# A change to a kernel

A Trainium2 kernel in raw Bass. Each change is traced through the code before it is run; then its result is given, and at the end why.

## The inputs

The reference program's inputs, by name, type and shape:

~~~text
x: float32 [128, 32, 128]
itok_B_0_8: int32 [128]
itok_B_0_2: int32 [128]
L0_cond_W1: float32 [10, 128, 32]
L0_cond_b1: float32 [10, 32]
L0_cond_W2: float32 [10, 32, 128]
L0_cond_b2: float32 [10, 128]
L0_cond_gamma: float32 [10, 128]
L0_cond_beta: float32 [10, 128]
L0_ffn_w_gate: float32 [512, 128]
L0_ffn_w_up: float32 [512, 128]
L0_ffn_w_down: float32 [128, 512]
L1_cond_wi: float32 [5, 128, 512]
L1_cond_wo: float32 [5, 512, 128]
L1_cond_swi: float32 [2, 128, 512]
L1_cond_swo: float32 [2, 512, 128]
L1_cond_g1: float32 [384, 128]
L1_cond_g2: float32 [128, 3]
L1_ffn_ln1_g: float32 [128]
L1_ffn_ln1_b: float32 [128]
L1_ffn_w_qkv: float32 [128, 384]
L1_ffn_b_qkv: float32 [384]
L1_ffn_w_o: float32 [128, 128]
L1_ffn_b_o: float32 [128]
L1_ffn_ln2_g: float32 [128]
L1_ffn_ln2_b: float32 [128]
L1_ffn_gate_w: float32 [128, 8]
L1_ffn_gate_b: float32 [8]
L1_ffn_W1: float32 [8, 128, 512]
L1_ffn_b1: float32 [8, 512]
L1_ffn_W2: float32 [8, 512, 128]
L1_ffn_b2: float32 [8, 128]
~~~

## The kernel

This version passes the check below. Parts that the changes do not touch are left out, as marked.

~~~python
from contextlib import ExitStack
import numpy as np
import concourse.bass as bass
from concourse import mybir
F32 = mybir.dt.float32
F32R = mybir.dt.float32r
BF16 = mybir.dt.bfloat16
I32 = mybir.dt.int32
ALU = mybir.AluOpType
ACT = mybir.ActivationFunctionType
AX = mybir.AxisListType.X
P = 128
# ... lines 13 to 15 left out
LA = LANG * AD
INNER = 512
TYPES, NSH = 5, 2
# ... lines 19 to 24 left out
W = SB * D
# ... lines 26 to 38 left out
B_WO = TYPES * KF
# ... lines 40 to 49 left out
def adaln_ffn_moe_kernel(nc, a, out):
# ... lines 51 to 66 left out
    with ctx:
# ... lines 68 to 81 left out
        with ExitStack() as cond:
            cwp = sb("cwp", [P, CB, 2, D], F32R, cond)
            with ExitStack() as layer0:
                w1 = sb("w1", [P, LA], stack=layer0)
                w2 = sb("w2a", [P, 3, D], stack=layer0)
# ... lines 87 to 94 left out
                KT = [(0, P), (P, P), (2 * P, LA - 2 * P)]
# ... lines 96 to 98 left out
                setup(nc, a, sb, pb, sem, x1, ident, tri, ones, hmask, type_slot, type_of_tile, xs_dram,
                      w1, w2, bias1, tab, lang1h, gb, wgq, wuq, wdq, wsc, KT, zero, x_loaded, w_loaded, rows_cleared)
                layer_zero(nc, a, sb, pb, sem, x1, ident, w1, w2, bias1, tab, lang1h, gb, KT, wgq, wuq, wdq, wsc,
# ... lines 102 to 109 left out
        biases = (sb("b1", [P, E * FF]), sb("b2", [P, E * D]), sb("ln2", [P, 2]), sb("w2", [P, E * FF]))
# ... lines 111 to 122 left out
        eng.wait_ge(signal, value)
def rolled(eng, step, tiles, unroll, drain, tail=1, head=1):
    for t in range(head * unroll):
        step(t // unroll, t, t % unroll)
    rounds = tiles // unroll
    with eng.Fori(head, rounds - tail) as n:
        for c in range(unroll):
            step(n, unroll * n + c, c)
    for t in range(tiles - tail * unroll, tiles + drain):
        step(t // unroll, t, t % unroll)
def behind(n, t, c, lag, unroll):
    return n + (c - lag) // unroll, t - lag, (c - lag) % unroll
def within(t, tiles):
    return not isinstance(t, int) or 0 <= t < tiles
def setup(nc, a, sb, pb, sem, x1, ident, tri, ones, hmask, type_slot, type_of_tile, xs_dram,
          w1, w2, bias1, tab, lang1h, gb, wgq, wuq, wdq, wsc, KT, zero, x_loaded, w_loaded, rows_cleared):
    with ExitStack() as st:
        braw = sb("s_braw", [P, LA], stack=st)
        traw = sb("s_traw", [P, 3, D], stack=st)
        bhi = sb("s_bhi", [2 * LO, LA], F32R, st)
        thi = sb("s_thi", [2 * LO, 3, D], F32R, st)
        ids = sb("s_ids", [2 * LO, B], I32, st)
        idf = sb("s_idf", [2 * LO, B], stack=st)
        ty = sb("s_ty", [P, 1], I32, st)
        tyf = sb("s_tyf", [P, 1], stack=st)
        consts = sb("s_consts", [P, 3 * P + HG + 1 + TYPES + S + TT], stack=st)
        ffw = sb("s_ffw", [P, 3, INNER], stack=st)
        tot = sb("s_tot", [P, 3], stack=st)
        msc = sb("s_msc", [P, 3], stack=st)
        inv = sb("s_inv", [P, 3], stack=st)
        rnd = sb("s_rnd", [P, 3, INNER], stack=st)
        t1h = sb("s_t1h", [P, TYPES], stack=st)
        cnt = sb("s_cnt", [P, TYPES], stack=st)
        cnti = sb("s_cnti", [P, TYPES], I32, st)
        cnts = sb("s_cnts", [P, TYPES], I32, st)
        padf = sb("s_padf", [P, TYPES], stack=st)
        endt = sb("s_endt", [P, TYPES], stack=st)
        offs = sb("s_offs", [P, TYPES], stack=st)
        slot = sb("s_slot", [P, TYPES], stack=st)
        slotw = sb("s_slotw", [P, TYPES], stack=st)
        slot1 = sb("s_slot1", [P, 1], stack=st)
        row1 = sb("s_row1", [P, 1], stack=st)
        tslot = sb("s_tslot", [P, S], stack=st)
        past = sb("s_past", [1, TYPES - 1, TT], stack=st)
        totile = sb("s_totile", [1, TT], stack=st)
        ps = pb("s_ps", [P, 512], stack=st)
        ps2 = pb("s_ps2", [P, 512], stack=st)
        ps3 = pb("s_ps3", [P, 512], stack=st)
        ps4 = pb("s_ps4", [P, 512], stack=st)
        ld_ty = sem("ld_ty", st)
        ld_t, ld_f, ld_c = (sem(n, st) for n in ("ld_t", "ld_f", "ld_c"))
        cleared, diag, sums, means, tabs, ranks, ty1h, step, gbd = (
            sem("s_" + n, st) for n in
            ("cleared", "diag", "sums", "means", "tabs", "ranks", "ty1h", "step", "gbd"))
        C_I, C_T, C_1, C_H, C_M, C_P, C_S, C_J = np.cumsum([0, P, P, P, HG, 1, TYPES, S]).tolist()
        with nc.Block() as block:
            @block.sync
            def _(sp):
                sp.dma_start(consts[:], a["consts"]).then_inc(ld_c, 16)
                sp.dma_start(x1[:, 0:SB, :], a["x"][:, 0:SB, :]).then_inc(x_loaded[0], 16)
                sp.dma_start(w1[:], a["W1"]).then_inc(w_loaded, 16)
                for k, (o, n) in enumerate(KT):
                    sp.dma_start(w2[0:n, k, :], a["W2"][o:o + n, :]).then_inc(w_loaded, 16)
                for n, name in enumerate(("w_gate", "w_up", "w_down")):
                    sp.dma_start(ffw[:, n, :], a[name]).then_inc(ld_f, 16)
                sp.wait_ge(cleared, 1)
                sp.dma_start(xs_dram.rearrange("(p j) d -> p j d", p=P), zero[:, None, :].to_broadcast([P, TT, D]))\
                    .then_inc(rows_cleared, 16)
            @block.scalar
            def _(act):
                act.dma_start(ty[:], a["types"]).then_inc(ld_ty, 16)
                act.dma_start(ids[:], a["langs"].to_broadcast([2 * LO, B])).then_inc(ld_t, 16)
                act.wait_ge(cleared, 2)
                for r in (0, LO):
                    act.dma_start(braw[r:r + LANG, :], a["b1"].to_broadcast([LANG, LA])).then_inc(ld_t, 16)
                    act.dma_start(traw[r:r + LANG, :, :], a["tab"]).then_inc(ld_t, 16)
                for q in range(1, NB):
                    act.dma_start(x1[:, q * SB:(q + 1) * SB, :], a["x"][:, q * SB:(q + 1) * SB, :])\
                       .then_inc(x_loaded[q], 16)
            @block.gpsimd
            def _(pool):
                pool.memset(zero[:], 0.0).then_inc(cleared, 1)
                pool.memset(braw[:], 0.0)
                pool.memset(traw[:], 0.0).then_inc(cleared, 1)
                pool.wait_ge(ld_t, 16 * 5)
                for n, r in enumerate((0, LO)):
                    v = braw[r:r + LO, :].rearrange("p (l c) -> p l c", l=LANG)
                    pool.affine_select(out=v, in_=v, compare_op=ALU.is_equal, fill=OFF if n == 0 else 0.0, base=0,
                                       pattern=[[-1, LANG], [0, AD]], channel_multiplier=1).then_inc(diag, 1)
                    pool.wait_ge(diag, n + 1)
            @block.vector
            def _(dve):
                done = [0]
                def link(ins):
# ... lines 217 to 222 stand in the diff
                nc.vector.tensor_copy(hmask[:], consts[:, C_H:C_M])
                link(nc.vector.tensor_copy(ones[:], consts[:, C_1:C_H]))
                dve.wait_ge(ld_ty, 16)
                link(nc.vector.tensor_copy(tyf[:], ty[:]))
                nc.vector.tensor_scalar(t1h[:], consts[:, C_P:C_S], tyf[:, 0:1], None, ALU.is_equal).then_inc(ty1h, 1)
                dve.wait_ge(ranks, 1)
                link(nc.vector.tensor_scalar(cnt[:], ps2[:, 0:TYPES], float(BT - 1), None, ALU.add))
                link(nc.vector.tensor_copy(cnti[:], cnt[:]))
                link(nc.vector.tensor_scalar(cnts[:], cnti[:], 2, 2, ALU.logical_shift_right, ALU.logical_shift_left))
                link(nc.vector.tensor_copy(padf[:], cnts[:]))
                link(nc.vector.tensor_copy(endt[:, 0:1], padf[:, 0:1]))
                for n in range(1, TYPES):
                    link(nc.vector.tensor_tensor(endt[:, n:n + 1], endt[:, n - 1:n], padf[:, n:n + 1], ALU.add))
                link(nc.vector.tensor_tensor(offs[:], endt[:], padf[:], ALU.subtract))
                link(nc.vector.tensor_tensor(slot[:], offs[:], ps3[:, 0:TYPES], ALU.add))
                link(nc.vector.tensor_tensor(slotw[:], slot[:], t1h[:], ALU.mult))
                link(nc.vector.tensor_reduce(slot1[:], slotw[:], AX, ALU.add))
                link(nc.vector.tensor_scalar(row1[:], slot1[:], float(S), None, ALU.mult))
                link(nc.vector.tensor_scalar(tslot[:], consts[:, C_S:C_J], row1[:, 0:1], None, ALU.add))
                nc.vector.tensor_copy(type_slot[:], tslot[:])
                lines = [1, TYPES - 1, TT]
                link(nc.vector.tensor_tensor(past[:], consts[0:1, None, C_J:C_J + TT].to_broadcast(lines),
                                             endt[0:1, 0:TYPES - 1, None].to_broadcast(lines), ALU.is_ge))
                link(nc.vector.tensor_reduce(totile[0:1, :], past[0:1, :, :].rearrange("p n j -> p j n"), AX, ALU.add))
                link(nc.vector.tensor_copy(type_of_tile[0:1, :], totile[0:1, :]))
                dve.wait_ge(ld_t, 16 * 5)
                link(nc.vector.tensor_copy(idf[:], ids[:]))
                nc.vector.tensor_scalar(lang1h[0:2 * LO, :], idf[:], consts[0:2 * LO, C_M:C_P], None, ALU.is_equal)
                nc.vector.tensor_copy(thi[:], traw[0:2 * LO])
                nc.vector.tensor_copy(tab[2 * LO:P], traw[2 * LO:P])
                nc.vector.tensor_copy(bias1[2 * LO:P, :], braw[2 * LO:P, :])
                nc.vector.tensor_copy(lang1h[2 * LO:P, :], braw[2 * LO:P, 0:B])
                dve.wait_ge(diag, 2)
                link(nc.vector.tensor_copy(bhi[:], braw[0:2 * LO, :]))
                nc.vector.tensor_copy(tab[0:LO], thi[0:LO].bitcast(F32))
                nc.vector.tensor_copy(bias1[0:LO, :], bhi[0:LO, :].bitcast(F32))
                nc.vector.tensor_tensor(tab[LO:2 * LO], traw[LO:2 * LO], thi[LO:2 * LO].bitcast(F32), ALU.subtract)
                nc.vector.tensor_tensor(bias1[LO:2 * LO, :], braw[LO:2 * LO, :], bhi[LO:2 * LO, :].bitcast(F32),
                                        ALU.subtract).then_inc(tabs, 1)
                dve.wait_ge(ld_f, 16 * 3)
                nc.vector.tensor_reduce(tot[:], ffw[:], AX, ALU.add, apply_absolute_value=True).then_inc(sums, 1)
                dve.wait_ge(means, 1)
                link(nc.vector.tensor_scalar(msc[:], ps[:, 0:3], 1.0 / (D * INNER), 1e-5, ALU.mult, ALU.max))
                link(nc.vector.tensor_scalar(wsc[:], msc[:], 1.0 / 127.0, None, ALU.mult))
                link(nc.vector.reciprocal(inv[:], msc[:]))
                for n in range(3):
                    link(nc.vector.tensor_scalar(rnd[:, n, :], ffw[:, n, :], inv[:, n:n + 1], MAGIC, ALU.mult, ALU.add))
                link(nc.vector.tensor_scalar(rnd[:], rnd[:], MAGIC - 1.0, MAGIC + 1.0, ALU.max, ALU.min))
                for n, q in enumerate((wgq[:], wuq[:], wdq[:].rearrange("p k d -> p (k d)"))):
                    link(nc.vector.tensor_scalar(q, rnd[:, n, :], MAGIC, None, ALU.subtract))
                dve.wait_ge(gbd, 1)
                link(nc.vector.tensor_copy(gb[:], ps4[:, 0:2 * D].rearrange("p (n d) -> p n d", n=2)))
            @block.tensor
            def _(pe):
                pe.wait_ge(ty1h, 1)
                nc.tensor.matmul(ps2[:, 0:TYPES], ones[:], t1h[:], start=True, stop=True)
                nc.tensor.matmul(ps3[:, 0:TYPES], tri[:], t1h[:], start=True, stop=True).then_inc(ranks, 1)
                pe.wait_ge(tabs, 1)
                nc.tensor.matmul(ps4[:, 0:2 * D], lang1h[:], tab[:, 0:2, :], start=True, stop=True).then_inc(gbd, 1)
                pe.wait_ge(sums, 1)
                nc.tensor.matmul(ps[:, 0:3], ones[:], tot[:], start=True, stop=True).then_inc(means, 1)
def layer_zero(nc, a, sb, pb, sem, x1, ident, w1, w2, bias1, tab, lang1h, gb, KT, wgq, wuq, wdq, wsc,
               type_slot, xs_dram, cwp, x_loaded, w_loaded, rows_cleared):
    NK = len(KT)
    NP2 = S // 2
    FIRST, LAST = -4, NB
    with ExitStack() as st:
        xT = sb("l_xT", [P, 2, W], stack=st)
        hid = sb("l_hid", [P, 2, 3, W], stack=st)
        aT = sb("l_aT", [P, W], stack=st)
        y = sb("l_y", [P, 2, SB, D], stack=st)
        bs = sb("l_bs", [P, SB, 6], stack=st)
        mv = sb("l_mv", [P, SB, 2], stack=st)
        ve = sb("l_ve", [P, SB], stack=st)
        rs = sb("l_rs", [P, 2, SB], stack=st)
        off = sb("l_off", [P, 2, SB], stack=st)
        half = sb("l_half", [P, SB], stack=st)
        nm = sb("l_nm", [P, 2, SB, D], stack=st)
        ng = sb("l_ng", [P, SB, D], stack=st)
        nrm = sb("l_nrm", [P, 2, SB, D], stack=st)
        amx = sb("l_amx", [P, SB], stack=st)
        sc = sb("l_sc", [P, SB], stack=st)
        qs = sb("l_qs", [P, SB], stack=st)
        sg = sb("l_sg", [P, 2, SB], stack=st)
        su = sb("l_su", [P, 2, SB], stack=st)
        xq = sb("l_xq", [P, SB, D], stack=st)
        xqT = sb("l_xqT", [P, 2, W], BF16, st)
        g = sb("l_g", [P, 2, INNER], stack=st)
        m = sb("l_m", [P, 2, 2, INNER], stack=st)
        mq = sb("l_mq", [P, 2, INNER], stack=st)
        mqT = sb("l_mqT", [P, 2, INNER], BF16, st)
        magic = sb("l_magic", [P, 1], stack=st)
        am2 = sb("l_am2", [P, 2], stack=st)
        sc2 = sb("l_sc2", [P, 2], stack=st)
        qs2 = sb("l_qs2", [P, 2, 2], stack=st)
        sd = sb("l_sd", [P, 2, 2], stack=st)
        raw = sb("l_raw", [P, 2, CHB, D], stack=st)
        turns = pb("l_turns", [P, SB, D], stack=st)
        pz = [pb(f"l_pz{n}", [P, W], stack=st) for n in range(2)]
        pa = pb("l_pa", [P, W], stack=st)
        pg = pb("l_pg", [P, INNER], stack=st)
        pu = pb("l_pu", [P, INNER], stack=st)
        pm = pb("l_pm", [P, INNER], stack=st)
        po = pb("l_po", [P, 2, D], stack=st)
        raw_loaded = [sem(f"l_raw_loaded{q}", st) for q in range(2)]
# ... lines 328 to 339 stand in the diff
            return 0 <= p < NP2
        with nc.Block() as block:
            @block.tensor
            def _(pe):
                turns_free = [None]
                pa_free = [None]
                def turn_x(b):
                    pe.wait_ge(x_loaded[b], 16)
                    if turns_free[0]:
                        pe.wait_ge(*turns_free[0])
                    after(pe, z_made, NK * (b - 1))
                    for u in range(SB):
                        last = nc.tensor.transpose(turns[:, u, :], x1[:, b * SB + u, :], ident[:])
                    last.then_inc(x_turned, 1)
                    turns_free[0] = (xT_made, b + 1)
                def first(b, k):
                    o, m_ = KT[k]
                    pe.wait_ge(xT_made, b + 1)
                    after(pe, hid_made, NK * b + k - 1)
                    z = pz[(NK * b + k) % 2]
                    nc.tensor.matmul(z[0:m_, :], w1[:, o:o + m_], xT[:, b % 2], start=True, stop=False)
                    nc.tensor.matmul(z[0:m_, :], bias1[:, o:o + m_], lang1h[:, None, :].to_broadcast([P, SB, B]),
                                     start=False, stop=True).then_inc(z_made, 1)
                def second(b):
                    pe.wait_ge(hid_made, NK * b + NK)
                    if pa_free[0]:
# ... lines 366 to 373 stand in the diff
                def turn_back(b):
                    pe.wait_ge(aT_made, b + 1)
                    if turns_free[0]:
                        pe.wait_ge(*turns_free[0])
                    for u in range(SB):
                        last = nc.tensor.transpose(turns[:, u, :], aT[:, u * B:(u + 1) * B], ident[:])
                    last.then_inc(a_turned, 1)
                    turns_free[0] = (y_made, b + 1)
                def turn_rows(b):
                    pe.wait_ge(xq_made, b + 1)
                    if turns_free[0]:
                        pe.wait_ge(*turns_free[0])
                    for u in range(SB):
                        last = nc.tensor.transpose(turns[:, u, :], xq[:, u, :], ident[:])
                    last.then_inc(xq_turned, 1)
                    turns_free[0] = (xqT_made, b + 1)
                def up(p, n):
                    s = 2 * p + n
                    b, c = s // SB, slice((s % SB) * D, (s % SB + 1) * D)
                    pe.wait_ge(xqT_made, b + 1)
                    after(pe, g_made, s)
                    nc.tensor.matmul(pg[:], xqT[:, b % 2, c], wgq[:], start=True, stop=True).then_inc(g_prod, 1)
                    after(pe, m_made, s)
                    nc.tensor.matmul(pu[:], xqT[:, b % 2, c], wuq[:], start=True, stop=True).then_inc(u_prod, 1)
                def turn_inner(p):
                    for n, dst in enumerate((pm, pa)):
                        pe.wait_ge(mq_made, 2 * p + n + 1)
                        if n == 0:
                            after(pe, mqT_made, 2 * p - 1)
                        elif pa_free[0]:
                            pe.wait_ge(*pa_free[0])
                        for k in range(KF):
                            last = nc.tensor.transpose(dst[:, k * P:(k + 1) * P], mq[:, n, k * P:(k + 1) * P], ident[:])
                        last.then_inc(m_turned, 1)
                    pa_free[0] = (mqT_made, 2 * p + 2)
                def down(p):
                    pe.wait_ge(mqT_made, 2 * p + 2)
                    after(pe, x1_made, p)
                    for n in range(2):
                        for k in range(KF):
                            last = nc.tensor.matmul(po[:, n, :], mqT[:, n, k * P:(k + 1) * P], wdq[:, k, :],
# ... lines 415 to 420 stand in the diff
                    if block_ok(i + 2):
                        second(i + 2)
                    if block_ok(i):
                        up(2 * i, 1)
                    if pair_ok(2 * i - 1):
                        turn_inner(2 * i - 1)
                    if block_ok(i + 2):
                        turn_back(i + 2)
                    if block_ok(i + 3):
                        first(i + 3, 0)
                    if pair_ok(2 * i - 1):
                        down(2 * i - 1)
                    if block_ok(i):
                        up(2 * i + 1, 0)
                    if block_ok(i + 3):
                        first(i + 3, 1)
                    if block_ok(i + 1):
                        turn_rows(i + 1)
                    if block_ok(i):
                        up(2 * i + 1, 1)
                        turn_inner(2 * i)
                    if block_ok(i + 3):
                        first(i + 3, 2)
                    if block_ok(i):
                        down(2 * i)
                    if block_ok(i + 4):
                        turn_x(i + 4)
            @block.scalar
            def _(act):
                def turned(b):
                    act.wait_ge(x_turned, b + 1)
                    after(act, z_made, NK * (b - 1))
                    act.activation(xT[:, b % 2], turns[:].rearrange("p u d -> p (u d)"), ACT.Copy).then_inc(xT_made, 1)
                def hidden(b, k):
                    m_ = KT[k][1]
                    act.wait_ge(z_made, NK * b + k + 1)
                    after(act, a_made, b - 1)
                    act.activation(hid[0:m_, b % 2, k, :], pz[(NK * b + k) % 2][0:m_, :], ACT.Relu).then_inc(hid_made, 1)
                def sums(b):
                    act.wait_ge(a_made, b + 1)
                    after(act, a_turned, b)
                    act.activation(aT[:], pa[:], ACT.Copy).then_inc(aT_made, 1)
                def normalise(b):
                    act.wait_ge(off_made, b + 1)
                    after(act, ng_made, b - 1)
                    for u in range(SB):
                        last = act.activation(nm[:, b % 2, u, :], y[:, b % 2, u, :], ACT.Identity,
                                              bias=off[:, b % 2, u:u + 1], scale=rs[:, b % 2, u:u + 1])
                    last.then_inc(nm_made, 1)
                def rows_turned(b):
                    act.wait_ge(xq_turned, b + 1)
                    after(act, u_prod, SB * (b - 1))
                    act.activation(xqT[:, b % 2, :], turns[:].rearrange("p u d -> p (u d)"), ACT.Copy, bias=-MAGIC)\
                       .then_inc(xqT_made, 1)
                def gate(p, n):
                    s = 2 * p + n
                    act.wait_ge(g_prod, s + 1)
                    after(act, m_made, s - 1)
                    act.activation(g[:, n, :], pg[:], ACT.Silu, scale=sg[:, (s // SB) % 2, s % SB:s % SB + 1])\
                       .then_inc(g_made, 1)
                def quantise(p):
                    act.wait_ge(qs2_made, p + 1)
                    after(act, m_turned, 2 * p)
                    for n in range(2):
                        act.activation(mq[:, n, :], m[:, p % 2, n, :], ACT.Identity, bias=magic[:],
                                       scale=qs2[:, p % 2, n:n + 1]).then_inc(mq_made, 1)
                def inner_turned(p):
                    for n, src in enumerate((pm, pa)):
                        act.wait_ge(m_turned, 2 * p + n + 1)
                        if n == 0:
                            after(act, o_made, p)
                        act.activation(mqT[:, n, :], src[:], ACT.Copy, bias=-MAGIC).then_inc(mqT_made, 1)
                act.wait_ge(magic_made, 1)
                for i in range(FIRST, LAST + 1):
                    if block_ok(i):
                        gate(2 * i, 0)
                    if pair_ok(2 * i - 1):
                        quantise(2 * i - 1)
                    if block_ok(i + 2):
                        sums(i + 2)
                    if block_ok(i):
                        gate(2 * i, 1)
                    if pair_ok(2 * i - 1):
                        inner_turned(2 * i - 1)
                    if block_ok(i + 3):
                        hidden(i + 3, 0)
                    if block_ok(i):
                        gate(2 * i + 1, 0)
                        quantise(2 * i)
                    if block_ok(i + 3):
                        hidden(i + 3, 1)
                    if block_ok(i + 1):
                        rows_turned(i + 1)
                    if block_ok(i + 2):
                        normalise(i + 2)
                    if block_ok(i):
                        gate(2 * i + 1, 1)
                        inner_turned(2 * i)
                    if block_ok(i + 3):
                        hidden(i + 3, 2)
                    if block_ok(i + 4):
                        turned(i + 4)
            @block.vector
            def _(dve):
                def residual(b):
                    dve.wait_ge(a_turned, b + 1)
                    after(dve, nm_made, b - 1)
                    nc.vector.tensor_tensor(y[:, b % 2], turns[:], x1[:, b * SB:(b + 1) * SB, :], ALU.add).then_inc(y_made, 1)
                def statistics(b):
                    dve.wait_ge(y_made, b + 1)
                    for u in range(SB):
                        last = nc.vector.bn_stats(bs[:, u, :], y[:, b % 2, u, :])
                    last.then_inc(stats, 1)
                    dve.wait_ge(stats, b + 1)
                    for u in range(SB):
                        last = nc.vector.bn_aggr(mv[:, u, :], bs[:, u, :])
                    last.then_inc(mv_made, 1)
                    dve.wait_ge(mv_made, b + 1)
                    after(dve, rs_made, b)
                    nc.vector.tensor_scalar(ve[:], mv[:, :, 1], EPS, None, ALU.add).then_inc(ve_made, 1)
                def offset(b):
                    dve.wait_ge(rs_made, b + 1)
                    nc.vector.scalar_tensor_tensor(off[:, b % 2], mv[:, :, 0], -1.0, rs[:, b % 2], ALU.mult, ALU.mult)\
                        .then_inc(off_made, 1)
                def rows(b):
                    dve.wait_ge(nrm_made, b + 1)
                    nc.vector.tensor_reduce(amx[:], nrm[:, b % 2], AX, ALU.max, apply_absolute_value=True).then_inc(amx_made, 1)
                    dve.wait_ge(amx_made, b + 1)
                    nc.vector.tensor_scalar(sc[:], amx[:], 1e-5, 1.0 / 127.0, ALU.max, ALU.mult).then_inc(sc_made, 1)
                    dve.wait_ge(sc_made, b + 1)
                    nc.vector.reciprocal(qs[:], sc[:]).then_inc(qs_made, 1)
                    after(dve, g_made, SB * (b - 1))
                    nc.vector.tensor_scalar(sg[:, b % 2], sc[:], wsc[:, 0:1], 127.0, ALU.mult, ALU.mult)
                    nc.vector.tensor_scalar(su[:, b % 2], sc[:], wsc[:, 1:2], 127.0, ALU.mult, ALU.mult)
                    dve.wait_ge(qs_made, b + 1)
                    after(dve, xq_turned, b)
                    for u in range(SB):
                        last = nc.vector.tensor_scalar(xq[:, u, :], nrm[:, b % 2, u, :], qs[:, u:u + 1], MAGIC,
                                                       ALU.mult, ALU.add)
                    last.then_inc(xq_made, 1)
                def inner(p, n):
                    s = 2 * p + n
                    dve.wait_ge(g_made, s + 1)
                    dve.wait_ge(u_prod, s + 1)
                    after(dve, mq_made, 2 * (p - 1))
                    nc.vector.scalar_tensor_tensor(m[:, p % 2, n, :], pu[:], su[:, (s // SB) % 2, s % SB:s % SB + 1],
                                                   g[:, n, :], ALU.mult, ALU.mult).then_inc(m_made, 1)
                def scales(p):
                    dve.wait_ge(m_made, 2 * p + 2)
                    nc.vector.tensor_reduce(am2[:], m[:, p % 2], AX, ALU.max, apply_absolute_value=True).then_inc(am_made, 1)
                    dve.wait_ge(am_made, p + 1)
                    nc.vector.tensor_scalar(sc2[:], am2[:], 1e-5, 1.0 / 127.0, ALU.max, ALU.mult).then_inc(sc2_made, 1)
                    dve.wait_ge(sc2_made, p + 1)
                    nc.vector.reciprocal(qs2[:, p % 2, :], sc2[:]).then_inc(qs2_made, 1)
                    nc.vector.tensor_scalar(sd[:, p % 2, :], sc2[:], wsc[:, 2:3], 127.0, ALU.mult, ALU.mult)
                def outer(p):
                    dve.wait_ge(o_made, p + 1)
                    for n in range(2):
# ... lines 579 to 584 stand in the diff
                        inner(2 * i, 0)
                        inner(2 * i, 1)
                        scales(2 * i)
                    if block_ok(i + 2):
                        residual(i + 2)
                        statistics(i + 2)
                    if pair_ok(2 * i - 1):
                        outer(2 * i - 1)
                    if block_ok(i + 1):
                        rows(i + 1)
                    if block_ok(i + 2):
                        offset(i + 2)
                    if block_ok(i):
                        inner(2 * i + 1, 0)
                        inner(2 * i + 1, 1)
                        scales(2 * i + 1)
                        outer(2 * i)
            @block.sync
            def _(sp):
                for n in range(CB // CHB):
                    if n >= 2:
                        sp.wait_ge(parted, 2 * n - 2)
                    sp.dma_start(raw[:, n % 2, :], a["cw"][:, n * CHB:(n + 1) * CHB, :]).then_inc(raw_loaded[n % 2], 16)
            @block.gpsimd
            def _(pool):
                def root(b):
                    pool.wait_ge(ve_made, b + 1)
                    after(pool, nm_made, b - 1)
                    pool.tensor_tensor(rs[:, b % 2], ve[:], half[:], ALU.pow).then_inc(rs_made, 1)
                def scale(b):
                    pool.wait_ge(nm_made, b + 1)
                    pool.tensor_tensor(ng[:], nm[:, b % 2], gb[:, 0:1, :].to_broadcast([P, SB, D]), ALU.mult)\
                        .then_inc(ng_made, 1)
                    pool.wait_ge(ng_made, b + 1)
                    after(pool, xq_made, b - 1)
                    pool.tensor_tensor(nrm[:, b % 2], ng[:], gb[:, 1:2, :].to_broadcast([P, SB, D]), ALU.add)\
                        .then_inc(nrm_made, 1)
                def part(n):
                    c = slice(n * CHB, (n + 1) * CHB)
                    pool.wait_ge(raw_loaded[n % 2], 16 * (n // 2 + 1))
                    pool.tensor_copy(cwp[:, c, 0], raw[:, n % 2]).then_inc(parted, 1)
                    pool.wait_ge(parted, 2 * n + 1)
                    pool.tensor_tensor(cwp[:, c, 1], raw[:, n % 2], cwp[:, c, 0].bitcast(F32), ALU.subtract)\
                        .then_inc(parted, 1)
                def scatter(p):
                    pool.wait_ge(x1_made, p + 1)
                    for s in (2 * p, 2 * p + 1):
                        pool.indirect_dma_start(xs_dram, bass.IndirectOffsetOnAxis(ap=type_slot[:, s:s + 1], axis=0),
                                                x1[:, s, :], None).then_inc(sent, 16)
                pool.memset(half[:], -0.5).then_inc(halfed, 1)
                pool.wait_ge(halfed, 1)
                pool.wait_ge(rows_cleared, 16)
                for i in range(FIRST, LAST + 1):
                    if block_ok(i + 2):
                        root(i + 2)
                    if pair_ok(2 * i - 2):
                        scatter(2 * i - 2)
                    if block_ok(i + 2):
                        scale(i + 2)
                    if pair_ok(2 * i - 1):
                        scatter(2 * i - 1)
                    if 0 <= i - FIRST < CB // CHB:
                        part(i - FIRST)
                pool.wait_ge(sent, 16 * S)
def typed_experts(nc, sb, pb, sem, ident, type_of_tile, xs_dram, eo_dram, cwp):
    U, R = TILE_UNROLL, 3
    with ExitStack() as st:
        xs = sb("e_xs", [P, U, D], stack=st)
        xh = sb("e_xh", [P, 2, P], F32R, st)
        xl = sb("e_xl", [P, 2, P], F32R, st)
        r = sb("e_r", [P, 2, FF], stack=st)
        hh = sb("e_hh", [P, 2, FF], F32R, st)
        hl = sb("e_hl", [P, 2, FF], F32R, st)
        yl = sb("e_yl", [P, 2, D], stack=st)
        y = sb("e_y", [P, R, D], stack=st)
        pT = [pb(f"e_pT{q}", [P, 512], stack=st) for q in range(2)]
        pz = [pb(f"e_pz{q}", [P, FF], stack=st) for q in range(2)]
        pt = [pb(f"e_pt{q}", [P, FF], stack=st) for q in range(2)]
        py = [pb(f"e_py{q}", [P, 4, D], stack=st) for q in range(2)]
        w1, w2 = (cwp[:, n * B_WO:(n + 1) * B_WO].rearrange("p (e k) w d -> p e k w d", e=TYPES) for n in range(2))
        loaded = [sem(f"e_loaded{q}", st) for q in range(U)]
        stored = [sem(f"e_stored{q}", st) for q in range(R)]
        x_turned, xh_made, xl_made, z_made, r_made, r_turned, hh_made, hl_made, y_summed, yl_made, y_made = (
            sem("e_" + n, st) for n in ("x_turned", "xh_made", "xl_made", "z_made", "r_made", "r_turned", "hh_made",
                                        "hl_made", "y_summed", "yl_made", "y_made"))
        with nc.Block() as block:
            @block.sync
            def _(sp):
                for q in range(U):
                    sp.dma_start(xs[:, q], xs_dram[q * P:(q + 1) * P, :]).then_inc(loaded[q], 16)
                def step(n, t, c):
                    if within(t + U, TT):
                        sp.wait_ge(x_turned, t + 1)
                        sp.dma_start(xs[:, c], xs_dram[bass.ds((t + U) * P, P), :]).then_inc(loaded[c], 16)
                    if within(t - 3, TT):
                        sp.wait_ge(y_made, t - 2)
                        sp.dma_start(eo_dram[bass.ds((t - 3) * P, P), :], y[:, (c - 3) % R]).then_inc(stored[(c - 3) % R], 16)
                rolled(sp, step, TT, U, 3)
                for q in range(R):
                    sp.wait_ge(stored[q], 16 * (TT // R))
            @block.tensor
            def _(pe):
                held = {}
                def weights_of(t, place):
                    if place not in held:
                        held[place] = pe.value_load(type_of_tile[0:1, bass.ds(t, 1)], min_val=0, max_val=TYPES - 1)
                    return held[place]
                def turn(n, t, c):
                    q = c % 2
                    pe.wait_ge(loaded[c], 16 * n + 16)
                    nc.tensor.transpose(pT[q][:, 0:P], xs[:, c], ident[:]).then_inc(x_turned, 1)
                def first(n, t, c):
                    q = c % 2
                    e = weights_of(t, c)
                    pe.wait_ge(xl_made, t + 1)
                    wh, wl = (w1[:, bass.ds(e, 1), :, n_, :].rearrange("p o k d -> p (o k) d") for n_ in range(2))
                    nc.tensor.matmul(pz[q][:], xh[:, q], wh, start=True, stop=False)
                    nc.tensor.matmul(pz[q][:], xh[:, q], wl, start=False, stop=False)
                    nc.tensor.matmul(pz[q][:], xl[:, q], wh, start=False, stop=True).then_inc(z_made, 1)
                def turn_hidden(n, t, c):
                    q = c % 2
                    pe.wait_ge(r_made, t + 1)
                    for k in range(KF):
                        last = nc.tensor.transpose(pt[q][:, k * P:(k + 1) * P], r[:, q, k * P:(k + 1) * P], ident[:])
                    last.then_inc(r_turned, 1)
                def second(n, t, c, place):
                    q = c % 2
                    e = weights_of(t, place)
                    pe.wait_ge(hl_made, t + 1)
                    after(pe, y_made, t - 1)
                    for k in range(KF):
                        w = w2[:, bass.ds(e, 1), k]
# ... lines 717 to 793 left out
def shared_experts(nc, a, sb, pb, sem, x1, ident, type_slot, eo_dram, qkv_dram, cwp, cres):
    with ExitStack() as st:
# ... lines 796 to 841 left out
        py = pb("c_py", [P, W], stack=st)
        pb_ = pb("c_pb", [P, SB, D], stack=st)
        pq = [pb(f"c_pq{n}", [P, W], stack=st) for n in range(2)]
        names = ("w_loaded wg_made wh_made wl_made bias_made bias_step bias_summed xb_made x_turned xh_made xl_made "
                 "z_made hh_made hl_made y_summed yT_made y_turned rows_made eo_loaded c_made stats mv_made ve_made "
                 "rs_made nm_made n_turned nh_made nl_made qkv_summed qkv_made qkv_stored halfed g_turned g_high g_low "
                 "g_z gh_made gl_made g_summed gT_made g_first gr_made g_second gate_step ge_made wgt_made").split()
        s_ = {n: sem("c_" + n, st) for n in names}
        (w_loaded, wg_made, wh_made, wl_made, bias_made, bias_step, bias_summed, xb_made, x_turned, xh_made, xl_made,
         z_made, hh_made, hl_made, y_summed, yT_made, y_turned, rows_made, eo_loaded, c_made, stats, mv_made, ve_made,
         rs_made, nm_made, n_turned, nh_made, nl_made, qkv_summed, qkv_made, qkv_stored, halfed, g_turned, g_high,
         g_low, g_z, gh_made, gl_made, g_summed, gT_made, g_first, gr_made, g_second, gate_step, ge_made,
         wgt_made) = (s_[n] for n in names)
# ... lines 855 to 858 left out
        with nc.Block() as block:
# ... lines 860 to 870 left out
            def _(pool):
                def gather(i):
# ... lines 873 to 876 left out
                    carry(pool, halfed)
# ... lines 878 to 886 left out
                pool.memset(half[:], -0.5).then_inc(halfed, 1)
# ... lines 888 to 1141 left out
def attention(nc, a, sb, pb, sem, ident, hmask, qkv_dram, att_dram, mwp):
# ... lines 1143 to 1148 left out
    with ExitStack() as st:
# ... lines 1150 to 1173 left out
        names = ("w_loaded qk_loaded grouped turned qs_made ks_made scored mx_made sub_made p_made ri_made "
                 "hones_made p_turned ptT_made vs_made o_summed oT_made w_summed att_made high low").split()
        s_ = {n: sem("t_" + n, st) for n in names}
        (w_loaded, qk_loaded, grouped, turned, qs_made, ks_made, scored, mx_made, sub_made, p_made, ri_made,
         hones_made, p_turned, ptT_made, vs_made, o_summed, oT_made, w_summed, att_made, high, low) = (s_[n] for n in names)
# ... lines 1179 to 1188 left out
        with nc.Block() as block:
# ... lines 1190 to 1241 left out
            def _(pe):
                def turn_qk(n):
# ... lines 1244 to 1246 left out
                    for w, dst in enumerate((pq, pk)):
# ... lines 1248 to 1387 left out
def second_norm(nc, a, sb, pb, sem, ident, ones, tri, x1, cres, att_dram, rows_dram, expert_of_tile,
                row_of_tile, row_low, row_high, biases):
    with ExitStack() as st:
# ... lines 1391 to 1399 left out
        b1, b2, gbc, w2 = biases
# ... lines 1401 to 1419 left out
        both = sb("d_both", [P, SB, E], BF16, st)
# ... lines 1421 to 1440 left out
        names = ("w_loaded x2_made x1_made stats mv_made ve_made rs_made nm_made h_turned hT_made copied "
                 "summed l_made halfed offs_made bias_summed gate_made dl_made ex_made totals prefix tagged "
                 "end_step late_loaded topped found chosen ranked picked placed w1_step weighed slotted none_made "
                 "ended tail_sent wide_made ids_made trash_made").split()
        s_ = {n: sem("d_" + n, st) for n in names}
        (w_loaded, x2_made, x1_made, stats, mv_made, ve_made, rs_made, nm_made, h_turned, hT_made, copied, summed,
         l_made, halfed, offs_made, bias_summed, gate_made, dl_made, ex_made, totals, prefix, tagged, end_step,
         late_loaded, topped, found, chosen, ranked, picked, placed, w1_step, weighed, slotted, none_made,
         ended, tail_sent, wide_made, ids_made, trash_made) = (s_[n] for n in names)
# ... lines 1450 to 1452 left out
        with nc.Block() as block:
            @block.sync
            def _(sp):
# ... lines 1456 to 1461 left out
                for i in range(NB - 2):
# ... lines 1463 to 1467 left out
                    if i == 2:
                        sp.dma_start(w2[:], a["mw"][:, M_W2:, :].rearrange("p m d -> p (m d)")).then_inc(late_loaded, 16)
# ... lines 1470 to 1477 left out
            def _(pool):
                pool.memset(none[:], 0.0).then_inc(none_made, 1)
                pool.memset(half[:], -0.5).then_inc(halfed, 1)
                pool.wait_ge(halfed, 1)
# ... lines 1482 to 1555 left out
            def _(dve):
                def statistics(i, q):
# ... lines 1558 to 1565 left out
                    nc.vector.tensor_tensor(v, v, x2[:, q], ALU.add).then_inc(x1_made, 1)
# ... lines 1567 to 1685 left out
def experts(nc, sb, pb, sem, ident, expert_of_tile, row_of_tile, row_low, row_high, rows_dram, y_dram, mwp,
            biases):
    U, R = 8, XR
    with ExitStack() as st:
        b1, b2, gbc, w2 = biases
# ... lines 1691 to 1702 left out
        py = [pb(f"x_py{q}", [P, 512], stack=st) for q in range(2)]
# ... lines 1704 to 1706 left out
        names = "x_turned xf_made xh_made xl_made z_made r_made r_turned hT_made y_summed bw_made to_made y_made".split()
        (x_turned, xf_made, xh_made, xl_made, z_made, r_made, r_turned, hT_made, y_summed, bw_made, to_made,
         y_made) = (sem("x_" + n, st) for n in names)
        with nc.Block() as block:
# ... lines 1711 to 1740 left out
            def _(pe):
# ... lines 1742 to 1760 left out
                def second(t):
# ... lines 1762 to 1764 left out
                    for k in range(KF):
                        last = nc.tensor.matmul(py[q][:, 0:D], hT[:, q, k * P:(k + 1) * P],
                                                w2[:, bass.ds(e * FF + k * D, D)], start=(k == 0), stop=(k == KF - 1))
# ... lines 1768 to 1839 left out
def combine(nc, sb, sem, x1, y_dram, out):
    with ExitStack() as st:
# ... lines 1842 to 1847 left out
        o_made = sem("f_o_made", st)
        y_view = y_dram[0:2 * T, :].rearrange("(k b s) d -> b k s d", k=2, b=B)
        with nc.Block() as block:
            @block.sync
            def _(sp):
# ... lines 1853 to 1855 left out
                with sp.Fori(1, NB // 2) as j:
                    for q in range(2):
                        sp.wait_ge(o_made, 2 * j + q - 1)
# ... lines 1859 to 1861 left out
            def _(act):
                with act.Fori(0, NB // 2) as j:
                    for q in range(2):
                        act.wait_ge(o_made, 2 * j + q + 1)
# ... lines 1866 to 1869 left out
            def _(dve):
                def total(n, i, q):
# ... lines 1872 to 1875 left out
                    nc.vector.tensor_tensor(o[:, q], t[:, q], x1[:, bass.ds(i * SB, SB), :], ALU.add).then_inc(o_made, 1)
# ... lines 1877 to 1952 left out
~~~

## The check

Each version is built for the chip and then run in the instruction-level simulator with its race detector on. The run must end, and the outputs must be finite and agree with the reference within bounds. A version can fail by a data race, a semaphore race, a deadlock, NaN or inf, wrong values, a read of memory that it has not written, or a refusal by the build. The simulator fills memory that was never written with NaN and refuses most reads of bytes that still belong to an earlier tile. The race detector takes semaphore waits and drains, with what follows from them, as order. Queue order serves between TensorE's matmuls and transposes, except in the row-tile case below; on another engine it does not order a compute instruction's write after an earlier compute instruction's read, whatever the distance. It also counts as data races, when nothing orders them, two engines on one PSUM bank and 32-partition quadrant, reads included; two matmuls from different row tiles of one tiling mode into one bank and quadrant; and two Pool instructions in which different Q7 cores both read or both write the same 16 partitions, the cores being counted from each operand's start partition. A wait on an engine's compute instruction covers its earlier compute instructions. Most reads of SBUF or PSUM bytes last written under another tensor's name are refused, padding included.

## Change 1, to the kernel above

~~~diff
--- before.py
+++ after.py
@@ -217,6 +217,7 @@
                     done[0] += 1
                     ins.then_inc(step, 1)
                     dve.wait_ge(step, done[0])
+                nc.vector.memset(w2[KT[-1][1]:P, len(KT) - 1, :], 0.0)
                 dve.wait_ge(ld_c, 16)
                 nc.vector.tensor_copy(ident[:], consts[:, C_I:C_T])
                 nc.vector.tensor_copy(tri[:], consts[:, C_T:C_1])
@@ -328,12 +329,12 @@
         sent = sem("b_sent", st)
         names = ("x_turned xT_made z_made hid_made a_made aT_made a_turned y_made stats mv_made ve_made rs_made off_made "
                  "nm_made ng_made nrm_made amx_made sc_made qs_made xq_made xq_turned xqT_made g_prod u_prod g_made m_made "
-                 "am_made sc2_made qs2_made mq_made m_turned mqT_made o_made x1_made parted halfed magic_made").split()
+                 "am_made sc2_made qs2_made mq_made m_turned mqT_made o_made x1_made parted halfed magic_made hid_padded").split()
         s_ = {n: sem("l_" + n, st) for n in names}
         (x_turned, xT_made, z_made, hid_made, a_made, aT_made, a_turned, y_made, stats, mv_made, ve_made, rs_made, off_made,
          nm_made, ng_made, nrm_made, amx_made, sc_made, qs_made, xq_made, xq_turned, xqT_made, g_prod, u_prod, g_made, m_made,
          am_made, sc2_made, qs2_made, mq_made, m_turned, mqT_made, o_made, x1_made, parted, halfed,
-         magic_made) = (s_[n] for n in names)
+         magic_made, hid_padded) = (s_[n] for n in names)
         def block_ok(b):
             return 0 <= b < NB
         def pair_ok(p):
@@ -366,8 +367,8 @@
                         pe.wait_ge(*pa_free[0])
                     nc.tensor.matmul(pa[:], tab[:, 2, :], lang1h[:, None, :].to_broadcast([P, SB, B]),
                                      start=True, stop=False)
-                    for k, (o, m_) in enumerate(KT):
-                        last = nc.tensor.matmul(pa[:], w2[0:m_, k, :], hid[0:m_, b % 2, k, :], start=False,
+                    for k in range(NK):
+                        last = nc.tensor.matmul(pa[:], w2[:, k, :], hid[:, b % 2, k, :], start=False,
                                                 stop=(k == NK - 1))
                     last.then_inc(a_made, 1)
                     pa_free[0] = (aT_made, b + 1)
@@ -415,6 +416,7 @@
                                                     start=(k == 0), stop=(k == KF - 1))
                     last.then_inc(o_made, 1)
                 pe.wait_ge(w_loaded, 16 * 4)
+                pe.wait_ge(hid_padded, 1)
                 for i in range(FIRST, LAST + 1):
                     if block_ok(i):
                         up(2 * i, 0)
@@ -579,6 +581,7 @@
                         v = x1[:, 2 * p + n, :]
                         last = nc.vector.scalar_tensor_tensor(v, po[:, n, :], sd[:, p % 2, n:n + 1], v, ALU.mult, ALU.add)
                     last.then_inc(x1_made, 1)
+                nc.vector.memset(hid[KT[-1][1]:P, :, NK - 1, :], 0.0).then_inc(hid_padded, 1)
                 nc.vector.memset(magic[:], MAGIC).then_inc(magic_made, 1)
                 for i in range(FIRST, LAST + 1):
                     if block_ok(i):
~~~

### Trace

1. Hunks, in order.
   - Setup, vector queue: a new `memset(w2[KT[-1][1]:P, len(KT) - 1, :], 0.0)` at the head, before `dve.wait_ge(ld_c, 16)`; no increment.
   - Names: `hid_padded` is appended to the name string and to the unpacked tuple.
   - `second(b)`: the three matmuls into `pa` take `w2[:, k, :]` and `hid[:, b % 2, k, :]`, 128 partitions each, in place of `0:m_`.
   - Tensor queue: `pe.wait_ge(hid_padded, 1)` before the loop.
   - Layer-zero vector queue: `memset(hid[KT[-1][1]:P, :, NK - 1, :], 0.0)` with an increment of `hid_padded`, before the memset of `magic`.

2. Shapes. `KT = [(0, P), (P, P), (2 * P, LA - 2 * P)]`, so chunks 0 and 1 already have m_ = 128 and only k = 2 changes. Let r = LA - 256. The values of `LANG` and `AD` are left out, so r is not printed. For 0 < r < 128 both memsets are nonempty. For r = 128 they would be empty operands, and some r would give an awkward start partition; which of these holds cannot be seen. The special third chunk suggests a true remainder, but that does not fix the number.

3. Who writes every byte now read from `w2`? For k = 0 and 1, `sp.dma_start(w2[0:n, k, :], ...)` writes all 128 partitions. For k = 2 the DMA writes 0:r and the memset writes r:128 of the same column block. Their union is the full block, under the name `w2a`. The partition ranges are disjoint, so the absence of order between memset and DMA costs nothing.

4. Is the unsignalled `w2` memset ordered before the tensor engine's read? Later on the same vector queue come `.then_inc(ty1h, 1)` and `.then_inc(tabs, 1)`. The setup tensor queue has `pe.wait_ge(ty1h, 1)` and `pe.wait_ge(tabs, 1)`. A wait on an engine's compute instruction covers its earlier compute instructions, so the memset is complete for the tensor engine before layer zero's first matmul. The DMA part is held by `pe.wait_ge(w_loaded, 16 * 4)`: one for w1, three for w2, 64 in total.

5. Does the extra memset disturb `link`? Its counter `done` starts at 0 and the memset does not touch `step`; the first `link` still waits for 1. The neighbour `wait_ge(ld_c, 16)` and the copies into `ident` share no bytes with `w2`.

6. Who writes every byte now read from `hid`? For b = 0: `hidden(0, 0)` and `hidden(0, 1)` fill 128 partitions of [0, 0] and [0, 1]; `hidden(0, 2)` fills 0:r of [0, 2]. The memset fills r:128 of index 2 for both parities, since its second index is `:`. For b = 1 the other parity is covered likewise. For b = 2 onward the activation rewrites only `hid[0:m_, ...]`, so the zeros survive through the last block NB - 1. Zero weights times zero values add 0, and no NaN of unwritten memory enters.

7. Could the `hid` memset race? Against ACT it is disjoint by partition in k = 2, and it does not touch k = 0 or 1. Against the tensor engine, `pe.wait_ge(hid_padded, 1)` precedes the loop, and `second(0)` comes at i = -2. Against setup tensors whose bytes `l_hid` may reuse: setup's vector, scalar, tensor and Pool work lies in a finished `nc.Block()`, and its local DMA targets are waited for by `ld_c`, `ld_t`, `ld_f` and `ld_ty`. What Block exit itself emits is not printed; `memset(magic[:], MAGIC)` likewise begins without a wait.

8. Can the new wait hang? The memset is the first vector instruction of the layer-zero block and waits for nothing. `hid_padded` gets one increment and has one waiter at 1, so neither a cycle nor an ambiguous meeting of increments exists.

9. The write-after-read of real `hid` rows: `hidden` has `after(act, a_made, b - 1)`, and `a_made` is incremented by the last of the matmuls, as before. The group into `pa` keeps `start=True` on the `tab` matmul and `stop` at k = 2. All four matmuls now span 128 rows, so no row-tile mixing into the `pa` bank remains; the output [128, W] is unchanged.

10. Operand legality: memsets write SBUF from the vector engine with a free pattern of [2, W] or [D], and partitions come from dim 0 alone, as the Trainium skill's SBUF page requires. Both matmul operands start at partition 0 with equal contraction 128. The name string and tuple both end with `magic_made hid_padded`, in the same order. One more semaphore is small growth.

11. Weighing: the riskiest access is the read of `hid[r:128, ..., 2, :]`, closed by the memset's increment and `pe.wait_ge(hid_padded, 1)`; for `w2` the setup wait on `tabs` closes it. The residue is the unprinted r, which could bring a build refusal. The forecast is a pass with unchanged values.

Verdict before the run: it passes the check (chance of passing: 90 in 100).

### Result

The version passed the check. It also gave the right result on a Trainium2 chip.

## Why change 1 passed

A near version failed with a data race:

~~~text
RaceCondition: Serialization hazard (Pool instruction with Q7 core 4 writing SBUF partitions 64-79 then Pool instruction with Q7 core 0 writing SBUF partitions 64-79): the earlier instruction is Pool instruction #6 and engine Pool is only synchronized with Pool instructions through #4 when the current instruction issues; two Q7 cores both reading, or both writing, the same 16 SBUF partitions at the same time can corrupt data and hang the Pool engine (seen on trn2 hardware). Make the Pool engine wait for the earlier instruction's completion before it issues the current one.
Earlier instruction:
I-82 :  PL Memset out=[dt.float32@s_braw_set:[[320, 128], [1, 320]]] mode=Const constant=0 
[cut]
~~~

From that version to this one:

~~~diff
--- before.py
+++ after.py
@@ -204,5 +204,4 @@
                 pool.memset(zero[:], 0.0).then_inc(cleared, 1)
                 pool.memset(braw[:], 0.0)
-                pool.memset(w2[KT[-1][1]:P, len(KT) - 1, :], 0.0)
                 pool.memset(traw[:], 0.0).then_inc(cleared, 1)
                 pool.wait_ge(ld_t, 16 * 5)
@@ -219,4 +218,5 @@
                     ins.then_inc(step, 1)
                     dve.wait_ge(step, done[0])
+                nc.vector.memset(w2[KT[-1][1]:P, len(KT) - 1, :], 0.0)
                 dve.wait_ge(ld_c, 16)
                 nc.vector.tensor_copy(ident[:], consts[:, C_I:C_T])
@@ -582,4 +582,5 @@
                         last = nc.vector.scalar_tensor_tensor(v, po[:, n, :], sd[:, p % 2, n:n + 1], v, ALU.mult, ALU.add)
                     last.then_inc(x1_made, 1)
+                nc.vector.memset(hid[KT[-1][1]:P, :, NK - 1, :], 0.0).then_inc(hid_padded, 1)
                 nc.vector.memset(magic[:], MAGIC).then_inc(magic_made, 1)
                 for i in range(FIRST, LAST + 1):
@@ -634,5 +635,4 @@
                         pool.indirect_dma_start(xs_dram, bass.IndirectOffsetOnAxis(ap=type_slot[:, s:s + 1], axis=0),
                                                 x1[:, s, :], None).then_inc(sent, 16)
-                pool.memset(hid[KT[-1][1]:P, :, NK - 1, :], 0.0).then_inc(hid_padded, 1)
                 pool.memset(half[:], -0.5).then_inc(halfed, 1)
                 pool.wait_ge(halfed, 1)
~~~

The place where this could most easily have broken is the choice of engine for the two padding memsets. The message prints `s_braw` as 320 wide, so LA is 320, `KT[-1][1]` is 320 - 256 = 64, and both start at partition 64.

In the near version `pool.memset(w2[KT[-1][1]:P, ...], 0.0)` followed `pool.memset(braw[:], 0.0)` with no wait between them. The cores are counted from the operand's start partition: core 4 writes 64-79 for `braw`, and core 0 writes 64-79 for a start of 64. The message names exactly those cores and I-82, the `braw` memset. The later instruction is cut, but before the next Pool wait only the `w2` memset starts at partition 64.

The rule comes from the message and the check: two Q7 cores may not both read or both write the same 16 partitions in two Pool instructions unless a wait or an explicit drain on Pool orders the two. Different tensors do not help. The GPSIMD page of the Trainium skill also says that consecutive Pool instructions are no barrier between cores.

Here `nc.vector.memset(w2[KT[-1][1]:P, len(KT) - 1, :], 0.0)` takes that instruction off Pool. `braw` and `traw` both start at partition 0, so each core keeps its own partitions. The later increments of `ty1h` and `tabs` cover the `w2` memset for the tensor engine; `hid_padded` covers the one on `hid`.

The trace in hindsight. Step 4 decided the order for `w2`, with steps 6 and 7 for `hid`; those reasons hold. 

The trace did not consider the Pool core hazard that the near version met. Step 10 only notes that memsets write "from the vector engine", without saying what that choice avoids.

Step 2 rested on a left-out number: the message now gives LA = 320, so r = 64, and both memsets are nonempty. The result settles its doubt about a build refusal. Step 7 left open what Block exit emits; the race detector found nothing there, and the code of that exit remains unprinted.

To carry over. When a memset of a partition remainder is added, check its engine and start partition: on Pool, a start of 64 right after a write of all 128 partitions from 0 puts different Q7 cores on the same partitions unless a wait or an explicit drain separates them.
